# A change to a kernel

A Trainium2 kernel in Tile. Each change is traced through the code before it is run; then its result is given, and at the end why.

## The reference

~~~python
import numpy as np
import jax
import jax.numpy as jnp
def _softmax(x, axis=-1):
    return jax.nn.softmax(x, axis=axis)
def _gelu(x):
    return jax.nn.gelu(x, approximate=True)
def _silu(x):
    return jax.nn.silu(x)
def _sigmoid(x):
    return jax.nn.sigmoid(x)
def _layernorm(x, axis=-1, eps=1e-05):
    m = jnp.mean(x, axis=axis, keepdims=True)
    v = jnp.var(x, axis=axis, keepdims=True)
    return (x - m) / jnp.sqrt(v + eps)
def _scatter_add(tgt, idx, src, axis=0):
    return tgt.at[idx].add(src)
def _segment_sum(src, seg, n):
    return jax.ops.segment_sum(src, seg, n)
kernel_name = 'mk_gnn_preln_d1_gnn_r8_98e71b'
def setup_inputs(seed: int=0):
    np.random.seed(seed)
    _w = jnp.asarray
    def _rec_inputs():
        import jax
        import jax.numpy as jnp
        _gk = jax.random.key(seed)
        x = -0.0005121 + 1.001 * jax.random.normal(jax.random.fold_in(_gk, 1), (12500, 64), jnp.float32)
        _s = jax.random.randint(jax.random.fold_in(_gk, 2), (100000,), 0, 12500, jnp.int32)
        _d = jax.random.randint(jax.random.fold_in(_gk, 3), (100000,), 0, 12500, jnp.int32)
        _loop = jnp.arange(12500, dtype=jnp.int32)
        src = jnp.concatenate([_s, _d, _loop])
        dst = jnp.concatenate([_d, _s, _loop])
        _o = jnp.argsort(dst, stable=True)
        src = src[_o]
        dst = dst[_o]
        edge_weight1 = jax.random.uniform(jax.random.fold_in(_gk, 12), (212500, 1), jnp.float32, 0.0, 0.999999)
        return (x, src, dst, edge_weight1)
    x, src, dst, edge_weight1 = _rec_inputs()
    def _L0_gnn_setup():
        import jax, jax.numpy as jnp
        import numpy as np
        N_NODES = 6250
        N_EDGES = 100000
        NODE_NF = 64
        HIDDEN_NF = 128
        def _linear_params(key, fan_in, fan_out):
            kw, kb = jax.random.split(key)
            bound = 1.0 / np.sqrt(fan_in)
            W = jax.random.uniform(kw, (fan_in, fan_out), minval=-bound, maxval=bound, dtype=jnp.float32)
            b = jax.random.uniform(kb, (fan_out,), minval=-bound, maxval=bound, dtype=jnp.float32)
            return (W, b)
        key = jax.random.key(seed)
        ks = jax.random.split(key, 8)
        h = jax.random.normal(ks[0], (N_NODES, NODE_NF), dtype=jnp.float32)
        row = jax.random.randint(ks[1], (N_EDGES,), 0, N_NODES)
        col = jax.random.randint(ks[2], (N_EDGES,), 0, N_NODES)
        dist = jax.random.uniform(ks[3], (N_EDGES, 1), dtype=jnp.float32)
        eW1, eb1 = _linear_params(ks[4], 2 * NODE_NF + 1, HIDDEN_NF)
        eW2, eb2 = _linear_params(ks[5], HIDDEN_NF, HIDDEN_NF)
        nW1, nb1 = _linear_params(ks[6], HIDDEN_NF + NODE_NF, HIDDEN_NF)
        nW2, nb2 = _linear_params(ks[7], HIDDEN_NF, NODE_NF)
        return {'h': h, 'row': row, 'col': col, 'dist': dist, 'eW1': eW1, 'eb1': eb1, 'eW2': eW2, 'eb2': eb2, 'nW1': nW1, 'nb1': nb1, 'nW2': nW2, 'nb2': nb2}
    _L0_gnn_all = _L0_gnn_setup()
    _L0_gnn_in = {k: v for k, v in _L0_gnn_all.items() if k in ('eW1', 'eb1', 'eW2', 'eb2', 'nW1', 'nb1', 'nW2', 'nb2')}
    del _L0_gnn_all
    return {'x': x, 'src': src, 'dst': dst, 'edge_weight1': edge_weight1, 'L0_gnn_eW1': _L0_gnn_in['eW1'], 'L0_gnn_eb1': _L0_gnn_in['eb1'], 'L0_gnn_eW2': _L0_gnn_in['eW2'], 'L0_gnn_eb2': _L0_gnn_in['eb2'], 'L0_gnn_nW1': _L0_gnn_in['nW1'], 'L0_gnn_nb1': _L0_gnn_in['nb1'], 'L0_gnn_nW2': _L0_gnn_in['nW2'], 'L0_gnn_nb2': _L0_gnn_in['nb2']}
def reference(x, src, dst, edge_weight1, L0_gnn_eW1, L0_gnn_eb1, L0_gnn_eW2, L0_gnn_eb2, L0_gnn_nW1, L0_gnn_nb1, L0_gnn_nW2, L0_gnn_nb2):
    import jax
    import jax.numpy as jnp
    def _L0_gnn_ref(h, row, col, dist, eW1, eb1, eW2, eb2, nW1, nb1, nW2, nb2):
        import jax, jax.numpy as jnp
        import numpy as np
        N_NODES = 6250
        N_EDGES = 100000
        NODE_NF = 64
        HIDDEN_NF = 128
        def _linear_params(key, fan_in, fan_out):
            kw, kb = jax.random.split(key)
            bound = 1.0 / np.sqrt(fan_in)
            W = jax.random.uniform(kw, (fan_in, fan_out), minval=-bound, maxval=bound, dtype=jnp.float32)
            b = jax.random.uniform(kb, (fan_out,), minval=-bound, maxval=bound, dtype=jnp.float32)
            return (W, b)
        edge_in = jnp.concatenate([h[row], h[col], dist], axis=1)
        e = jax.nn.silu(edge_in @ eW1 + eb1)
        e = jax.nn.silu(e @ eW2 + eb2)
        agg = jax.ops.segment_sum(e, row, num_segments=h.shape[0])
        node_in = jnp.concatenate([h, agg], axis=1)
        out = jax.nn.silu(node_in @ nW1 + nb1) @ nW2 + nb2
        return out
    h = jnp.maximum(_layernorm(x, axis=-1), 0.0)
    x = x + _L0_gnn_ref(h, src, dst, edge_weight1, L0_gnn_eW1, L0_gnn_eb1, L0_gnn_eW2, L0_gnn_eb2, L0_gnn_nW1, L0_gnn_nb1, L0_gnn_nW2, L0_gnn_nb2)
    return x
_drawn_inputs = setup_inputs
def setup_inputs(seed=0):
    import zlib
    import numpy as np
    out = dict(_drawn_inputs(seed))
    spreads = {}
    factors = {'edge_weight1': 43.543, 'L0_gnn_eb1': 2.706, 'L0_gnn_nb1': 4.602}
    for name, (base, spread) in spreads.items():
        noise = np.random.default_rng([zlib.crc32(name.encode()), seed]).standard_normal(out[name].shape)
        drawn = base * np.exp(spread * noise) if base else spread * noise
        out[name] = jnp.asarray(drawn.astype(out[name].dtype))
    for name, factor in factors.items():
        out[name] = (out[name] * factor).astype(out[name].dtype)
    return out
~~~

## The kernel

This version passes the check below. Parts that the changes do not touch are left out, as marked.

~~~python
import itertools
from contextlib import ExitStack
import concourse.bass as bass
import concourse.tile as tile
from concourse import mybir
from concourse._compat import with_exitstack
from concourse.masks import make_identity
F32 = mybir.dt.float32
F32R = mybir.dt.float32r
F16 = mybir.dt.float16
BF16 = mybir.dt.bfloat16
I32 = mybir.dt.int32
AF = mybir.ActivationFunctionType
OP = mybir.AluOpType
AX = mybir.AxisListType
PSUM = bass.MemoryType.PSUM
DRAM = bass.MemoryType.DRAM
P = 128
L = 125
WL = 60
STEP = 25
SPAN = 3 * STEP + WL
# ... lines 23 to 26 left out
TB = BLK // P
PAIR = 2 * BLK
G = 4
W = 144
EPS = 1e-5
LEVELS = [(1, 18, 0), (1, 32, 0), (2, 57, 32), (2, 79, 96), (2, 100, 96), (2, 121, 128), (1, 133, 64), (1, 144, 64)]
LEVELS += [(1, 158, 32), (1, 168, 64), (1, 178, 96), (1, 188, 96), (1, 199, 64), (1, 208, 96)]
ENDS = [P * sum(n for n, _, _ in LEVELS[: w + 1]) for w in range(len(LEVELS))]
SURE = [end - spare for end, (_, _, spare) in zip(ENDS, LEVELS)]
ROWS = ENDS[-1]
CAP = ROWS // P
FIRST = 4
# ... lines 39 to 45 stand in the diff
def halves(ap):
    return ap.bitcast(F32R)
@with_exitstack
def tile_gnn(ctx: ExitStack, tc: tile.TileContext, x, src, dst, ew, eW1, eb1, eW2, eb2, nW1, nb1, nW2, nb2, out):
    nc = tc.nc
    N, D = x.shape
    H = eW2.shape[0]
    E = src.shape[0]
    assert D == 64 and H == P and N % L == 0
    NB = N // L
# ... lines 56 to 60 left out
    work = ExitStack()
    work.enter_context(
# ... lines 63 to 66 left out
    const = ctx.enter_context(tc.tile_pool(name="const", bufs=1))
    dram = ctx.enter_context(tc.tile_pool(name="dram", bufs=1, space=DRAM))
    q = dram.tile([(NB * CAP + 1) * P, W], F32, name="q")
    zeros = const.tile([ZP, P * G * W // ZP], F32, name="zeros")
    nc.gpsimd.memset(zeros, 0.0)
    quads = q[: NB * ROWS, :].rearrange("(b s) w -> b (s w)", s=G * ROWS)
    fills = [
        (w, B, r)
        for w, (_, _, spare) in enumerate(LEVELS)
        for r in range(SURE[w], ENDS[w], P)
        for B in range(0, NB // G, ZB)
    ]
    ready_at = {w: FILL0 + FILL_EACH * i + FILL_LATE for i, (w, _, _) in enumerate(fills)}
    filled = {w: [] for w in ready_at}
    def fill(w, B, r):
        part = quads[B : B + ZB, r * G * W : min(r + P, ENDS[w]) * G * W].rearrange("b (r n) -> r b n", r=ZP)
        i = nc.scalar.dma_start(part, zeros[:, None, : part.shape[-1]].to_broadcast(list(part.shape))).ins
        for group in ("rows", "loads"):
            tc.declare_no_dep(i, group=group, reason="rows of ranks that lie before the empty slots")
        tc.add_to_no_dep_group(f"fills{w}", i)
        filled[w].append(i.name)
    def rows16(dma, to, of):
        for part in (slice(0, 112), slice(112, L)):
            dma(to[part], of[part])
    CH = 12
    NE, EARLY, FIRST_PAIRS = 16, 30, 3
    x_rows = x.rearrange("(l b) d -> l b d", b=NB)
    feeding, listing = ExitStack(), ExitStack()
    fp = feeding.enter_context(tc.tile_pool(name="fp", bufs=3, side="right"))
    fp1 = feeding.enter_context(tc.tile_pool(name="fp1", bufs=1, side="right"))
    lp = listing.enter_context(tc.tile_pool(name="lists", bufs=1, side="right"))
    xss = [fp1.tile([P, CH, D], F32, name=f"xs{i}") for i in range(3)]
    x0 = lp.tile([P, NE, D], F32, name="x0")
    srcR = lp.tile([NP, PAIR], I32, name="srcR")
    NT = -(-NP // HB)
    dstR = lp.tile([P, NT, 2, HALF], I32, name="dstR")
    sf, t = (lp.tile([NP, PAIR], F32, name=n) for n in ("sf", "t"))
    f = lp.tile([P, NT, 2, HALF], F32, name="f")
    lo = lp.tile([P, NT, 2], F32, name="lo")
    ewR, ewH = (lp.tile([NP, PAIR], F32, name=n) for n in ("ewR", "ewH"))
    ident = const.tile([P, P], F32, name="ident")
# ... lines 108 to 116 stand in the diff
    for a in range(2):
        half = slice(a * D, (a + 1) * D)
        nc.gpsimd.dma_start(w1[half, :, :], eW1[: 2 * D, :].rearrange("(s k) f -> k s f", s=2))
    NW = 3
    wins = [const.tile([P, 2, 2, 2, H], F32, name=f"win{i}") for i in range(NW)]
    sels = [const.tile([P, P], BF16, name=f"sel{i}") for i in range(NW)]
    nc.gpsimd.memset(wins[0], 0.0)
    nc.gpsimd.memset(srcR[96:NP, LAST:], N)
    nc.gpsimd.memset(ewR[96:NP, LAST:], 0.0)
# ... lines 126 to 153 left out
    three = lp.tile([3, H], F32, name="three")
    three2 = lp.tile([3, 2, H], F32, name="three2")
    ew0 = lp.tile([2 * 2, HALF], F32, name="ew0")
    ew0s = [lp.tile([2 * 2, HALF], F32, name=f"ew0{i}") for i in range(2)]
    nc.scalar.dma_start(three[0:2, :], rows_of(eW1[2 * D : 2 * D + 1, :], 2))
# ... lines 159 to 163 left out
    ones = const.tile([1, P], F32, name="ones")
    nc.vector.memset(ones, 1.0)
    warm = const.tile([1, 1], F32, name="warm")
    nc.scalar.activation(warm, ones[:, 0:1], AF.Sqrt)
    none = const.tile([P, NB], BF16, name="none")
    bad = const.tile([P, 2], F32, name="bad")
    part, part1, same, plus = (const.tile([P, 1], F32, name=n) for n in ("part", "part1", "same", "plus"))
    flag_i = const.tile([1, 1], I32, name="flag_i")
    row = const.tile([P, 2], F32, name="row")
    extras = [const.tile([P, 2, HALF], F32, name=f"extra{i}") for i in range(2)]
# ... lines 174 to 180 stand in the diff
        nc.scalar.copy(extra, plus[:, :, None].to_broadcast([P, 2, HALF]))
    nc.vector.memset(none, 0.0)
    nc.vector.tensor_copy(part, part_i)
    nc.vector.tensor_scalar(plus, part, HB - 0.5, None, op0=OP.is_gt)
    nc.vector.scalar_tensor_tensor(same, plus, -float(HB), part, op0=OP.mult, op1=OP.add)
    nc.vector.tensor_copy(row[:, 0:1], same)
    nc.vector.tensor_scalar(row[:, 1:2], plus, float(STEP), None, op0=OP.mult)
    nc.vector.tensor_scalar(plus, same, float(WL + 2), None, op0=OP.is_equal)
    nc.vector.scalar_tensor_tensor(same, plus, -1e6, same, op0=OP.mult, op1=OP.add)
    extra_row(extras[0])
    nc.vector.tensor_scalar(before, diff, 0.5, float(G), op0=OP.is_gt, op1=OP.mult)
    def tables():
# ... lines 193 to 199 stand in the diff
        yield
        nc.vector.tensor_scalar(since, diff, 0.5, float(G), op0=OP.is_lt, op1=OP.mult)
        nc.vector.memset(earlier, 0.0)
        for j in range(1, TB):
            nc.vector.memset(earlier[:, j, :j], float(G))
        nc.vector.memset(bad, 0.0)
        nc.vector.tensor_scalar(part1, part, 1.0, None, op0=OP.add)
        yield
    ta = dram.tile([P * NB, 2 * H], F32, name="ta")
    tb = dram.tile([P * NB, 2 * H], F32, name="tb")
    ews = dram.tile([2, NP, 2, 2, HALF], F32, name="ews")
    rowsD = const.tile([P, NT, 2, HALF], BF16, name="rowsD")
    tb0 = dram.tile([P * NE, 2 * H], F32, name="tb0")
    tb00 = dram.tile([P * G, 2 * H], F32, name="tb00")
    ta_buckets, tb_buckets = (t.rearrange("(l b) f -> l b f", b=NB) for t in (ta, tb))
    def product(s, hr, ps, tag, to):
        abs_ = []
        for a in range(2):
# ... lines 218 to 236 stand in the diff
    base_i = const.tile([1, NT * HB], I32, name="base_i")
    def last_rows_of(win):
        for a in range(2):
            at = a * HB + WL
            nc.gpsimd.dma_start(win[at : at + 3, :, a], three2[:, None].to_broadcast([3, 2, 2, H]))
    for xs in xss:
        nc.gpsimd.memset(xs, 0.0)
    w2 = const.tile([P, H], F32, name="w2")
    w1g = const.tile([P, H], F32, name="w1g")
    w2n = const.tile([P, D], F32, name="w2n")
    nb1c = const.tile([P, 1], F32, name="nb1c")
    nb2b = const.tile([P, D], F32, name="nb2b")
    b2f = const.tile([P, G, H], F32, name="b2f")
    eb2r = b2f[0:1, 0, :]
    def later_weights():
        nc.sync.dma_start(b2f[0:1], bass.AP(tensor=eb2.tensor, offset=eb2.offset, ap=[[0, 1], [0, G], [1, H]]))
        nc.sync.dma_start(w2, eW2)
        nc.sync.dma_start(w1g, nW1[D:, :])
# ... lines 255 to 257 left out
        for a in range(2):
            nc.sync.dma_start(w1n[a * D : (a + 1) * D, :], nW1[:D, :])
    out_rows = out.rearrange("(l b) d -> l b d", b=NB)
    def nodes_in(B, sb):
        b = B * G
        xr = sb.tile([L, G, D], F32, name="xr")
        rows16(nc.sync.dma_start, xr, x_rows[:, b : b + G, :])
        nc.gpsimd.tensor_tensor(xr, xr, nb2b[:L, None, :].to_broadcast([L, G, D]), op=OP.add)
        zo = sb.tile([P, G * L], F32, name="zo")
        nc.sync.dma_start(zo, own[:, B, :])
        return xr, zo
    def nodes(B, xr, zo, ps, sb, tag, bank=None, then=()):
        b = B * G
        sums = aggT[:, b : b + G, :].rearrange("p t l -> p (t l)")
        zs = sb.tile([P, G, L], F32, name="zs")
        zsv = zs.rearrange("p t l -> p (t l)")
        if bank is not None:
            nc.tensor.matmul(bank, w1g, sums, start=False, stop=True, skip_group_check=True)
            nc.scalar.activation(zsv, bank, AF.Silu, bias=nb1c)
        else:
            z = ps.tile([P, G * L], F32, name="z", tag=tag)
            nc.tensor.matmul(z, w1g, sums, start=True, stop=True)
            nc.vector.tensor_tensor(zo, z, zo, op=OP.add)
            nc.scalar.activation(zsv, zo, AF.Silu, bias=nb1c)
        yield
        o = ps.tile([L, G, D], F32, name="o", tag=tag)
# ... lines 284 to 286 left out
        os_ = sb.tile([L, G, D], F32, name="os")
# ... lines 288 to 293 left out
    ld = ctx.enter_context(tc.tile_pool(name="ld", bufs=3))
    wk = ctx.enter_context(tc.tile_pool(name="wk", bufs=2))
    cnt = ctx.enter_context(tc.tile_pool(name="cnt", bufs=1))
    qsp = ctx.enter_context(tc.tile_pool(name="qs", bufs=8))
    top = ctx.enter_context(tc.tile_pool(name="to", bufs=6))
    with work:
        mm = work.enter_context(tc.tile_pool(name="mm", bufs=4, space=PSUM))
        p2p = work.enter_context(tc.tile_pool(name="p2", bufs=2, space=PSUM))
        sgp = work.enter_context(tc.tile_pool(name="sg", bufs=1, space=PSUM))
        misc = sgp.tile([P, G * P], F32, name="misc")
        upto, numbers, spots = misc[:, :NB], misc[:, NB : 2 * NB], misc[:, 2 * NB : 2 * NB + L]
        bank = misc[:, : G * L]
        nc.tensor.matmul(misc, before, none[:, 0:1].to_broadcast([P, G * P]), start=True, stop=True)
        def zones():
# ... lines 308 to 310 left out
            yield from zone_steps()
            nc.vector.tensor_copy(upto, zone)
            yield
        def zone_steps():
            nc.vector.tensor_scalar(zone, nodes1[:, :NB], -(0.5 + G / 2), 1.0 / G, op0=OP.add, op1=OP.mult)
            nc.vector.tensor_scalar(zone, zone, float(3 * 2**22), None, op0=OP.add)
            nc.vector.tensor_scalar(zone, zone, -float(3 * 2**22), None, op0=OP.add)
            nc.vector.scalar_tensor_tensor(zone, zone, float(ROWS * G - G), numbers, op0=OP.mult, op1=OP.add)
# ... lines 319 to 321 left out
        needed = [min(w for w, (_, end, _) in enumerate(LEVELS) if s < end) for s in range(nblocks)]
# ... lines 323 to 329 left out
        def spread(s):
            if s < nblocks:
                p, g = s // 2, s % 2
                bc = mm.tile([P, HALF], F32, name="bc", tag="mm")
                nc.tensor.matmul(bc, sels[p % NW], rowsD[:, p // HB, g], start=True, stop=True)
                lists[s] = bc
        def load(s, rows=True):
            if s < nblocks:
# ... lines 338 to 342 left out
                assert s < EARLY or len(done_b) == NB // G
                if g == 0:
                    of = identb[:, p % HB :: HB][:, :, None].to_broadcast([P, 2, HB])
                    nc.scalar.copy(sels[p % NW].rearrange("p (a m) -> p a m", a=2), of)
                    at = nc.sync.value_load(base_i[:, p : p + 1], min_val=0, max_val=end - SPAN)
                    for a in range(2):
                        rows = table[bass.ds(at, SPAN), :]
                        of = [[2 * H, WL], [4 * STEP * H, 2], [1, 2 * H]]
                        of = bass.AP(tensor=rows.tensor, offset=rows.offset + 2 * a * STEP * H, ap=of)
                        nc.sync.dma_start(win[a * HB : a * HB + WL, :, a].rearrange("p g k h -> p g (k h)"), of)
                blk[s] = [win[:, g], ld.tile([P, HALF], F32, name="pick")]
            if rows:
                load_rows(s + 1)
        def count(s):
            if s >= nblocks:
                return
            for _ in before_count.pop(s, ()):
                pass
# ... lines 361 to 398 left out
            nc.vector.tensor_tensor(terms[:, :, :NB], oh, upto[:, None, :].to_broadcast([P, TB, NB]), op=OP.mult)
            rank = wk.tile([P, TB], F32, name="rank")
            nc.vector.tensor_reduce(rank, terms, AX.X, OP.add)
            to = top.tile([P, TB], I32, name="to")
            nc.vector.tensor_scalar(to[:, : -(-n // P)], rank[:, : -(-n // P)], float(NB * ROWS), None, op0=OP.min)
            ranked[s] = to
            yield
        def counted(s):
            nc.tensor.matmul(upto, since, summed.pop(s), start=False, stop=True, skip_group_check=True)
            limits = [(SURE[w] + 0.1, OP.is_gt) for w in ready_at if s + 1 == ready_at[w]]
            closed = s + 1 == nblocks or needed[s + 1] != needed[s]
            if closed:
                limits.append((SURE[needed[s]] - 0.1, OP.is_lt))
            if s + 1 == nblocks:
                limits.append((ROWS + 0.1, OP.is_gt))
            for limit, op in limits:
                u = wk.tile([1, NB + 1], F32, name="u")
                nc.vector.tensor_tensor(u[:, :NB], upto[:1], zone[:1], op=OP.subtract)
# ... lines 417 to 421 left out
        def flagged():
            s = wk.tile([P, 1], F32, name="s")
            nc.vector.tensor_tensor(s, bad[:, 0:1], bad[:, 1:2], op=OP.add)
            turned_ = mm.tile([1, P], F32, name="turned", tag="mm")
            nc.tensor.transpose(turned_, s, ident)
# ... lines 427 to 429 left out
        def send(s):
            p, g = s // 2, s % 2
            win, pick = blk.pop(s)
# ... lines 433 to 435 left out
            to = ranked.pop(s)
            places = locE[:, g * TB : (g + 1) * TB, p].rearrange("p (a i t) -> p i t a", a=2, i=2)
            for i in range(2):
                mine = [(t, k) for t, k in enumerate(two) if t // 2 == i]
                qp = mm.tile([P, 2, 2, H], F32, name="qp", tag="mm")
                for t, k in mine:
                    for v in range(2):
                        nc.tensor.matmul(
                            qp[:, t % 2, :k],
                            halves(pick[:, t * P : (t + 1) * P]),
                            halves(win[:, :k, v]),
# ... lines 447 to 450 left out
                same = [(slice(0, 2), 2)] if mine == [(2 * i, 2), (2 * i + 1, 2)] else [
                    (slice(t % 2, t % 2 + 1), k) for t, k in mine
                ]
                for ts, k in same:
                    nc.scalar.copy(qs[:, ts, :k, :H], qp[:, ts, :k, :])
                for ts, k in same:
                    at = places[:, i, ts, :k]
                    nc.scalar.copy(qs[:, ts, :k, H:], at[:, :, :, None].to_broadcast(list(at.shape) + [W - H]))
                for a in range(2):
                    for t in range(2 * i, 2 * i + 2):
# ... lines 461 to 464 left out
                        ins = nc.gpsimd.indirect_dma_start(
                            out=q[:],
                            out_offset=bass.IndirectOffsetOnAxis(ap=to[:k, j : j + 1], axis=0),
# ... lines 468 to 470 left out
                        tc.declare_no_dep(ins, group="rows", reason="each edge has a row of its own")
# ... lines 472 to 477 left out
                        tc.add_to_no_dep_group("rows", ins)
                        tc.add_to_no_dep_group(f"rows{needed[s]}", ins)
# ... lines 480 to 482 left out
        def send_all(s0, s1):
            for s in range(s0, s1):
                load(s + 2, s != 1)
                i, rest = divmod(s - FILL0, FILL_EACH)
                if rest == 0 and 0 <= i < len(fills):
                    fill(*fills[i])
                if s == 0:
                    for _ in send(s):
                        pass
                for j, _ in enumerate(itertools.zip_longest(send(s) if s else (), count(s + 1))):
# ... lines 493 to 495 left out
                    pending[needed[s]] -= j == PIECES - 1
# ... lines 497 to 500 left out
        batches = [(w, B, n) for w, (n, _, _) in enumerate(LEVELS) for B in range(NB // G)]
        steps = [(w, B, n, g) for w, B, n in batches for g in range(n)]
        PIECES = 1 + TB // G
        pending = [needed.count(w) for w in range(len(LEVELS))]
        batch, st, fetched = {}, {}, []
        final = (len(LEVELS) - 1) * (NB // G)
        most = max(n for _, _, n in batches)
        def fetch(i):
            if i >= len(batches):
                return
            c, B, n = batches[i]
            assert not any(pending[: c + 1])
            at = B * G * ROWS + G * (ENDS[c] - n * P)
            qt = ld2.tile([P, G * most, W], F32, name="qt")
            ins = nc.sync.dma_start(
                qt[:, : G * n, :].rearrange("p j w -> p (j w)"),
                q[at : at + G * n * P, :].rearrange("(p j) w -> p (j w)", p=P),
            ).ins
            for later in range(c + 1, len(LEVELS)):
                tc.declare_no_dep(ins, group=f"rows{later}", reason="these ranks were full before")
            tc.add_manual_dep(ins, last_rows[LEVELS[c][1] - 1].name, AFTER)
            tc.add_to_no_dep_group("loads", ins)
            batch[c, B] = [qt, None, None]
        def fetch_a(i):
# ... lines 525 to 535 stand in the diff
        def s_turn(k):
            tops = st[k]["one"].rearrange("p g l -> p (g l)").bitcast(BF16)
            lr = mm.tile([L, G, P], F32, name="lr", tag="mm")
            for t in range(G):
                nc.tensor.matmul(lr[:, t, :], tops[:, 2 * t * L + 1 : 2 * (t + 1) * L : 2], identb, start=True, stop=True)
            st[k]["lr"] = lr
        def s_one_t(k):
            oneT = wk.tile([L, G, P], F32, name="oneT")
            nc.scalar.copy(halves(oneT), st[k].pop("lr"))
# ... lines 545 to 550 stand in the diff
                nc.tensor.matmul(
                    pt[:, t, :], qt[:, j, :H], ident, is_transpose=True, start=t == 0, stop=False, skip_group_check=True
                )
            for b, same in itertools.groupby(range(G), lambda t: tiles[t][1]):
                same = list(same)
                cols = slice(same[0], same[-1] + 1)
                for i in range(2):
                    nc.tensor.matmul(
                        pt[:, cols, :],
                        halves(a[:L, b, i * H : (i + 1) * H]),
                        halves(oneT[:, cols, :]),
                        start=False,
                        stop=i == 1,
                        skip_group_check=True,
# ... lines 565 to 568 left out
            c, B, n, g = steps[k]
            if c == len(LEVELS) - 1:
                node_in[B] = nodes_in(B, ndp[0])
            if g == n - 1:
                i = c * (NB // G) + B
                while len(fetched) <= i + NQ and (len(fetched) < final or i + 3 >= final):
                    fetched.append(0)
                    fetch(len(fetched) - 1)
                fetch_a(c * (NB // G) + B + NA)
        def s_one(k):
            (qt, _, _), tiles = of(k)
            c, B, n, g = steps[k]
            wide = [P, G // n, n, L]
            loc = qt[:, : G * n, H : H + 1].rearrange("p (j b) w -> p b j w", b=G)
            one = ones_.tile([P, G, L], F32, name="one")
# ... lines 584 to 590 left out
        def s_bias(k):
            p2 = p2p.tile([P, G, H], F32, name="p2")
            nc.scalar.copy(p2, b2f)
            st[k]["p2"] = p2
        def s_p2(k):
            e1, p2 = st[k].pop("e1"), st[k].pop("p2")
            for t in range(G):
                nc.tensor.matmul(
                    p2[:, t, :], e1[:, t, :], w2, start=False, stop=t == G - 1, skip_group_check=True
# ... lines 600 to 603 left out
        def s_seg(k):
            c, B, n, g = steps[k]
            item, tiles = of(k)
            if g == 0:
                item[2] = sgp.tile([P, G, L], F32, name="seg")
            e2, one = st[k].pop("e2"), st[k].pop("one")
            for t, (j, b) in enumerate(tiles):
                nc.tensor.matmul(item[2][:, b, :], e2[:, t, :], one[:, t, :], start=j < G, stop=j >= G * (n - 1))
        def s_add(k):
            c, B, n, g = steps[k]
            if g < n - 1:
                return
            v = aggT[:, B * G : B * G + G, :]
            seg = batch.pop((c, B))[2]
# ... lines 618 to 621 left out
            if c == len(LEVELS) - 1:
                if B == 0:
                    nc.vector.tensor_copy(bank, node_in[0][1])
                then = [lambda: node_in[B + 1][1]] if B + 1 < NB // G else []
                tails.append(nodes(B, *node_in[B], mm, ndp[1], "mm", bank, then))
# ... lines 627 to 630 left out
        hooks = sum(1 for s in turn if s is None)
        def norm(xs, n):
            xs = xs[:, :n, :]
            wide = [P, n, D]
            mean = fp.tile([P, NE], F32, name="mean")[:, :n]
            nc.vector.tensor_reduce(mean, xs, AX.X, OP.add)
            nc.vector.tensor_scalar(mean, mean, 1.0 / D, None, op0=OP.mult)
            cen = fp1.tile([P, CH, D], F32, name="cen")[:, :n]
            nc.vector.tensor_tensor(cen, xs, mean[:, :, None].to_broadcast(wide), op=OP.subtract)
            nc.scalar.activation(xs, cen, AF.Square)
            yield
            var = fp.tile([P, NE], F32, name="var")[:, :n]
            nc.vector.tensor_reduce(var, xs, AX.X, OP.add)
            nc.vector.tensor_scalar(var, var, 1.0 / D, EPS, op0=OP.mult, op1=OP.add)
# ... lines 645 to 647 left out
            nc.vector.scalar_tensor_tensor(xs, cen, 0.0, var[:, :, None].to_broadcast(wide), op0=OP.max, op1=OP.mult)
            yield
        def turned(xs, g):
            ht = mm.tile([P, G // 2, P], F32, name="ht", tag="mm")
            for i in range(G // 2):
                nc.tensor.transpose(
                    ht[:, i, :], xs[:, g + 2 * i : g + 2 * i + 2, :].rearrange("p j d -> p (j d)"), ident
                )
            hr = fp.tile([P, G // 2, P], F32, name="hr")
            nc.scalar.copy(hr, ht)
            return hr
# ... lines 659 to 666 stand in the diff
            for to in ([tb00.rearrange("(p j) f -> p j f", j=G)] if g == 0 else []) + [rows]:
                nc.sync.dma_start(to, got.rearrange("p g k h -> p g (k h)"))
            yield
        def loaded(b0, n, xs):
            for part_ in (slice(0, 112), slice(112, L)):
                nc.sync.dma_start(xs[part_, :n, :], x_rows[part_, b0 : b0 + n, :])
            yield
        def normed(b0, n, xs):
            yield from norm(xs, n)
            yield
            ready.add(b0)
        def products(b0, g, xs):
            assert b0 in ready
# ... lines 680 to 700 stand in the diff
            yield
        def turns(todo, width):
            todo, doing = [x if type(x) is tuple else (None, x) for x in todo], []
            while todo or doing:
                if todo and len(doing) < width and (todo[0][0] is None or todo[0][0] in ready):
                    doing.append(todo.pop(0)[1])
                for d in list(doing):
                    if next(d, 0) == 0:
                        doing.remove(d)
                    else:
                        yield
        lim = lp.tile([P, NT], F32, name="lim")
        more = lp.tile([P, 1], F32, name="more")
        def limits():
            nc.vector.memset(lim, float(NB * P - SPAN))
            nc.vector.tensor_scalar(
                lim[:, 0:1], row[:, 0:1], EARLY / 2 - 0.5, float((NB - NE) * P), op0=OP.is_gt, op1=OP.mult
            )
            nc.vector.tensor_scalar(
                more, row[:, 0:1], FIRST_PAIRS - 0.5, float((NE - G) * P), op0=OP.is_gt, op1=OP.mult
            )
            nc.vector.scalar_tensor_tensor(lim[:, 0:1], lim[:, 0:1], float(G * P - SPAN), more, op0=OP.add, op1=OP.add)
        def destinations(T):
            firstf = fp.tile([P, 1], F32, name="firstf")
            nc.scalar.copy(firstf, dstR[:, T, 0, 0:1])
            first = mm.tile([P, 1], F32, name="first", tag="mm")
            nc.tensor.matmul(first, twice, firstf, start=True, stop=True)
            yield
            base = fp.tile([P, 1], F32, name="base")
            nc.vector.tensor_tensor(base, first, lim[:, T : T + 1], op=OP.min)
            lot = mm.tile([1, P], F32, name="lot", tag="mm")
            nc.tensor.transpose(lot, base, ident)
# ... lines 733 to 735 left out
            nc.scalar.copy(base_i[:, T * HB : (T + 1) * HB], lot[:, :HB])
            yield
            nc.scalar.copy(f[:, T], dstR[:, T])
            yield
            nc.vector.tensor_tensor(rowsD[:, T], f[:, T], lo[:, T, :, None].to_broadcast([P, 2, HALF]), op=OP.subtract)
            yield
        def sources(h):
            of = slice(h * BLK, (h + 1) * BLK)
            nc.scalar.copy(sf[:, of], srcR[:, of])
            yield
            nc.vector.tensor_scalar(t[:, of], sf[:, of], 0.5 - NB / 2, 1.0 / NB, op0=OP.add, op1=OP.mult)
# ... lines 747 to 749 left out
            nc.vector.scalar_tensor_tensor(sf[:, of], t[:, of], -float(NB), sf[:, of], op0=OP.mult, op1=OP.add)
            yield
            for v, to in ((t, locE), (sf, bkt)):
                for k0 in range(h * TB, (h + 1) * TB, 4):
                    tr = mm.tile([P, 4, NP], F32, name="tr", tag="mm")
                    for k in range(4):
                        nc.tensor.transpose(tr[:, k, :], v[:, (k0 + k) * P : (k0 + k + 1) * P], ident[:NP, :NP])
                    nc.scalar.add(to[:, k0 : k0 + 4, :], tr, 1.0 if to is locE else 0.0)
                    yield
        def first_weights():
            nc.scalar.copy(halves(ew0s[0]), ew0)
            yield
            nc.vector.tensor_tensor(ew0s[1], ew0, ew0s[0], op=OP.subtract)
# ... lines 763 to 765 left out
        def edge_weights():
            nc.vector.tensor_tensor(ewR, ewR, ewH, op=OP.subtract)
# ... lines 768 to 772 left out
        def checks():
            ends = lp.tile([P, 2, 2 * NT], F32, name="ends")
            fv, low = f.rearrange("p t g e -> p (t g) e"), lo.rearrange("p t g -> p (t g)")
            for i, (op, sign, limit) in enumerate(((OP.max, 1.0, WL - 0.5), (OP.min, -1.0, 0.5))):
                for j in range(2 * NT):
                    nc.vector.tensor_reduce(ends[:, i, j : j + 1], fv[:, j : j + 1, :], AX.X, op)
                    yield
                nc.vector.tensor_tensor(ends[:, i, :], ends[:, i, :], low, op=OP.subtract)
                nc.vector.tensor_scalar(ends[:, i, :], ends[:, i, :], sign, limit, op0=OP.mult, op1=OP.is_gt)
                yield
            nc.vector.tensor_reduce(bad[:, 0:1], ends.rearrange("p i g -> p (i g)"), AX.X, OP.max)
            yield
        def groups():
            starts = list(range(0, NB, CH))
            size = lambda b0: min(CH, NB - b0)
            of = [(b0, size(b0), xss[i % len(xss)]) for i, b0 in enumerate(starts)]
            todo = [loaded(*of[0]), loaded(*of[1]), normed(*of[0])]
            for i, b0 in enumerate(starts):
                if i + 2 < len(starts):
                    todo.append((b0, loaded(*of[i + 2])))
                todo += [(b0, products(b0, g, of[i][2])) for g in range(0, size(b0), G)]
# ... lines 794 to 800 stand in the diff
            made = [first_rows(g) for g in range(0, NE, G)]
            before_count = {1: src1, 2: edge_weights()}
            firstw = first_weights()
            consts, zone_ = tables(), zones()
            next(rows_)
            next(consts)
            next(lists_)
            limits()
            next(rows_)
            next(firstw)
            next(lists_)
            next(rows_)
            next(lists_)
            next(src0)
            next(made[0])
            next(lists_)
            nc.vector.tensor_copy(halves(three2[:, 0, :]), three)
# ... lines 818 to 824 stand in the diff
            load(1, rows=False)
            load_sources(1)
            for part_ in (lists_, zone_, zone_, zone_):
                next(part_)
            for _ in src0:
                pass
            extra_row(extras[1])
            count0 = count(0)
            next(count0)
            next(consts)
            for _ in count0:
                pass
# ... lines 837 to 843 stand in the diff
                    nc.scalar.copy(halves(ewH), ewR)
                    load_x0(G, NE)
                    load_destinations(1)
# ... lines 847 to 853 stand in the diff
                nc.tensor.matmul(p2, ones, b2f[0:1], start=True, stop=True)
# ... lines 855 to 860 stand in the diff
        ndp = []
        pieces = send_all(2 * FIRST, nblocks)
        LEAD = 3 * PIECES
        total = PIECES * (nblocks - 2 * FIRST)
        goal_of = lambda w: min(PIECES * (LEVELS[w][1] - 2 * FIRST) + LEAD, total)
        for done in range(1, goal_of(0) + 1):
            next(pieces)
            for _ in range(3):
                next(feed, None)
        for i in range(NQ):
            fetch(i)
            fetched.append(i)
# ... lines 873 to 876 left out
        for w in range(1, len(LEVELS)):
            start = w * (NB // G) - (NQ if w < len(LEVELS) - 1 else 3)
            by = sum(x[2] for x in batches[: start + 1]) - 2
            marks.append((hooks * (by - first), goal_of(w)))
        opens = [PIECES * (end - 2 * FIRST) for _, end, _ in LEVELS]
        now = PLAN_FETCH
        sent_by = {n + 1: PLAN_SENT * (n + 1 - opens[0]) for n in range(done)}
        sent = sent_by[done]
        at = 0
        ending = [(s_add, -2), (s_seg, -1), None, None, (s_add, -1), None, None]
        for k in range(first, len(steps) + 1):
# ... lines 888 to 894 stand in the diff
                    goal = n0 + (n1 - n0) * (at + 1 - t0) / max(t1 - t0, 1)
                    if ndp:
                        goal = n1 if at + 1 == t1 else n0
                    while done < total and (done + 1 <= goal + 0.001 or ndp and sent - now < PLAN_AHEAD):
                        next(pieces, None)
                        done += 1
                        now = max(now + PLAN_PIECE, sent - PLAN_ROOM)
# ... lines 902 to 907 stand in the diff
                            for name, bufs in (("nd_in", NQ + 1), ("nd", 3)):
                                ndp.append(work.enter_context(tc.tile_pool(name=name, bufs=bufs, side="right")))
                    if tails and next(tails[0], 0) == 0:
                        tails.pop(0)
                else:
                    f, ahead = s
                    if 0 <= k + ahead < len(steps):
                        f(k + ahead)
        for t in tails:
            for _ in t:
                pass
    flag = nc.values_load(flag_i[0:1, 0:1], min_val=0, max_val=1000)
    with tc.If(flag > 0):
        general_sums(tc, N, E, NB, H, src, dst, ew, ta, tb, aggT, eW1[2 * D : 2 * D + 1, :], eb1, w2, ident, ones, eb2r, part)
        with tc.tile_pool(name="fin", bufs=2) as fin, tc.tile_pool(name="fps", bufs=4, space=PSUM) as fps:
            for B in range(NB // G):
                for _ in nodes(B, *nodes_in(B, fin), fps, fin, "fps"):
                    pass
def general_sums(tc, N, E, NB, H, src, dst, ew, ta, tb, aggT, w1d_row, eb1, w2, ident, ones, eb2r, part):
# ... lines 927 to 929 left out
    with ExitStack() as ctx:
        gd = ctx.enter_context(tc.tile_pool(name="gd", bufs=1, space=DRAM))
        gc = ctx.enter_context(tc.tile_pool(name="gc", bufs=1))
        gw = ctx.enter_context(tc.tile_pool(name="gw", bufs=1))
        gp = ctx.enter_context(tc.tile_pool(name="gp", bufs=1, space=PSUM))
# ... lines 935 to 944 left out
        diff = gc.tile([P, P], I32, name="diff")
        nc.gpsimd.iota(diff, pattern=[[1, P]], base=0, channel_multiplier=-1)
        before = gc.tile([P, P], F32, name="before")
        nc.vector.tensor_scalar(before, diff, 0.0, None, op0=OP.is_lt)
        spare = gc.tile([P, 1], F32, name="spare")
        nc.vector.tensor_scalar(spare, part, float(N), None, op0=OP.add)
        def tile_of(at, n):
            col = lambda v: v[bass.ds(at, n)].rearrange("(p o) -> p o", o=1)
            si = gw.tile([P, 1], I32, name="si")
            nc.sync.dma_start(si[:n], col(src))
            di = gw.tile([P, 1], I32, name="di")
# ... lines 956 to 959 left out
            nc.vector.tensor_scalar(pre[:n], w1d[:n], w[:n], None, op0=OP.mult)
            nc.vector.tensor_tensor(pre[:n], pre[:n], eb1b[:n], op=OP.add)
            for k, (idx, table) in enumerate(((si, ta[:]), (di, tb[:]))):
                got = gw.tile([P, 2 * H], F32, name=f"got{k}")
                nc.gpsimd.indirect_dma_start(
                    out=got[:n],
# ... lines 966 to 969 left out
                nc.vector.tensor_tensor(got[:n, :H], got[:n, :H], got[:n, H:], op=OP.add)
                nc.vector.tensor_tensor(pre[:n], pre[:n], got[:n, :H], op=OP.add)
# ... lines 972 to 974 left out
            nc.tensor.transpose(srow[:n, :n], sf[:n].to_broadcast([n, n]), ident[:n, :n])
# ... lines 976 to 978 left out
            nc.vector.tensor_tensor(scr[:n, :n], same[:n, :n], before[:n, :n], op=OP.mult)
            off = gw.tile([P, 1], F32, name="off")
            nc.vector.tensor_reduce(off[:n], scr[:n, :n], AX.X, OP.max)
            to = gw.tile([P, 1], F32, name="gto")
            nc.vector.tensor_tensor(to[:n], spare[:n], sf[:n], op=OP.subtract)
            nc.vector.tensor_tensor(to[:n], to[:n], off[:n], op=OP.mult)
            ti = gw.tile([P, 1], I32, name="gti")
            nc.vector.tensor_tensor(ti[:n], to[:n], sf[:n], op=OP.add)
            pt = gp.tile([P, P], F32, name="gpt")
            nc.tensor.transpose(pt[:, :n], pre[:n], ident[:n, :n])
# ... lines 989 to 998 left out
            nc.scalar.copy(add[:n], ps[:n])
# ... lines 1000 to 1010 left out
        for b in range(NB):
            sb = gw.tile([L, H], F32, name="sb")
            nc.sync.dma_start(sb, sums[: NB * L, :].rearrange("(l b) d -> l b d", b=NB)[:, b, :])
            tp = gp.tile([P, L], F32, name="tp")
            nc.tensor.transpose(tp, sb, ident[:L, :L])
            nc.scalar.copy(aggT[:, b, :], tp)
# ... lines 1017 to 1021 left out
def kernel(**inputs):
# ... lines 1023 to 1025 left out
    from concourse import mybir as _mybir
    from concourse.bass_utils import run_bass_kernel_spmd as _run
    nc = _bacc.Bacc("TRN2", target_bir_lowering=False, num_devices=1)
    arrays, args = {}, []
    for name in _INS:
        a = _np.ascontiguousarray(inputs[name])
        arrays[f"in_{name}_dram"] = a
        args.append(nc.dram_tensor(f"in_{name}_dram", a.shape, _mybir.dt.from_np(a.dtype), kind="ExternalInput").ap())
    for i, (shape, dtype) in enumerate(_OUTS):
        dt = _mybir.dt.from_np(_np.dtype(dtype))
        args.append(nc.dram_tensor(f"out_{i}_dram", shape, dt, kind="ExternalOutput").ap())
# ... lines 1037 to 1040 left out
~~~

## The check

Each version is built for the chip and then run in the instruction-level simulator with its race detector on. The run must end, and the outputs must be finite and agree with the reference within bounds. A version can fail by a data race, a semaphore race, a deadlock, NaN or inf, wrong values, a read of memory that it has not written, or a refusal by the build. The simulator fills memory that was never written with NaN and refuses most reads of bytes that still belong to an earlier tile. Tile gives a tile its slot at its first write; tiles of one tag take their slots in the order in which the code first writes them, while other ready work may be reordered; a deadlock over slots is found when the kernel is built.

## Change 1, to the kernel above

~~~diff
--- before.py
+++ after.py
@@ -39,7 +39,7 @@
 ZP, ZB = 96, 5
 FILL0, FILL_EACH, FILL_LATE = 22, 2, 8
 PLAN_STEP, PLAN_PIECE, PLAN_SENT, PLAN_FETCH = {1: 3.4, 2: 2.95}, 0.55, 3.4, 8.0
-PLAN_AHEAD, PLAN_ROOM = 30.0, 36.0
+PLAN_AHEAD, PLAN_ROOM, PLAN_FIRST = 30.0, 36.0, (2.6, 0.0)
 AFTER = mybir.DependencyInfo(mybir.DependencyClass.Sync, mybir.DependencyReason.DATA)
 def rows_of(ap, parts):
     return bass.AP(tensor=ap.tensor, offset=ap.offset, ap=[[0, parts], [1, ap.shape[-1]]])
@@ -108,9 +108,9 @@
     make_identity(nc, ident)
     part_i = const.tile([P, 1], I32, name="part_i")
     nc.gpsimd.iota(part_i, pattern=[[0, 1]], base=0, channel_multiplier=1)
-    nodes_i = const.tile([P, L], I32, name="nodes_i")
+    nodes_i = lp.tile([P, L], I32, name="nodes_i")
     nc.gpsimd.iota(nodes_i, pattern=[[1, L]], base=1, channel_multiplier=0)
-    diff = const.tile([P, P], I32, name="diff")
+    diff = lp.tile([P, P], I32, name="diff")
     nc.gpsimd.iota(diff, pattern=[[1, P]], base=0, channel_multiplier=-1)
     w1 = const.tile([P, 2, H], F32, name="w1")
     w1n = const.tile([P, H], F32, name="w1n")
@@ -174,7 +174,6 @@
     twice = lp.tile([P, P], F32, name="twice")
     nodes1 = const.tile([P, L], F32, name="nodes1")
     zone = const.tile([P, NB], F32, name="zone")
-    less = const.tile([P, P], F32, name="less")
     identb, before, since = (const.tile([P, P], BF16, name=n) for n in ("identb", "before", "since"))
     earlier = const.tile([P, TB, TB], BF16, name="earlier")
     def extra_row(extra):
@@ -193,7 +192,6 @@
         nc.vector.tensor_copy(
             twice.rearrange("k (a m) -> k a m", a=2), ident[:, None, :HB].to_broadcast([P, 2, HB])
         )
-        nc.vector.tensor_scalar(halves(less), ident, -1.0, None, op0=OP.mult)
         yield
         nc.vector.tensor_copy(identb, ident)
         nc.vector.tensor_copy(nodes1, nodes_i)
@@ -218,19 +216,15 @@
             half = slice(a * D, (a + 1) * D)
             ab = ps.tile([P, G // 2, H], F32, name="ab", tag=tag)
             for i in range(G // 2):
-                nc.tensor.matmul(
-                    ab[:, i], hr[half, i, :], w1[half, s, :], start=i == 0, stop=False, skip_group_check=True
-                )
+                nc.tensor.matmul(ab[:, i], hr[half, i, :], w1[half, s, :], start=True, stop=True)
             abs_.append(ab)
         to = to.rearrange("l (i a) k h -> l a k i h", a=2)
         for a in range(2):
             nc.scalar.copy(halves(to[:, a, 0]), abs_[a])
+        yield
         for a in range(2):
-            nc.tensor.matmul(
-                abs_[a], halves(less), halves(to[:, a, 0]), start=False, stop=True, skip_group_check=True
-            )
-        for a in range(2):
-            nc.scalar.copy(halves(to[:, a, 1]), abs_[a])
+            nc.vector.tensor_tensor(halves(to[:, a, 1]), abs_[a], to[:, a, 0], op=OP.subtract)
+    hd = dram.tile([P, NB // 2, P], F32, name="hd")
     own = dram.tile([P, NB // G, G * L], F32, name="own")
     bkt = const.tile([P, 2 * TB, NP], BF16, name="bkt")
     locE = const.tile([P, 2 * TB, NP], BF16, name="locE")
@@ -525,11 +519,34 @@
             if i >= len(batches):
                 return
             c, B, n = batches[i]
-            while B not in done_a:
+            a = lda.tile([P, G, 2 * H], F32, name="a")
+            if c == 0:
+                making[B] = made_a(B, a)
+                next(making[B])
+            else:
+                nc.sync.dma_start(a, ta_buckets[:, B * G : B * G + G])
+            batch[c, B][1] = a
+        making = {}
+        def made_a(B, a):
+            while B not in done_b:
                 next(feed)
-            a = lda.tile([P, G, 2 * H], F32, name="a")
-            nc.sync.dma_start(a, ta_buckets[:, B * G : B * G + G])
-            batch[c, B][1] = a
+            hr = late.tile([P, G // 2, P], F32, name="hrl")
+            nc.sync.dma_start(hr, hd[:, B * G // 2 : (B + 1) * G // 2, :])
+            for _ in range(3):
+                yield
+            yield from product(0, hr, mm, "mm", a.rearrange("p g (k h) -> p g k h", k=2))
+            yield
+            nc.sync.dma_start(ta_buckets[:, B * G : B * G + G], a)
+            zo = [mm.tile([P, G // 2, L], F32, name="zo", tag="mm") for _ in range(2)]
+            for h in range(2):
+                half = slice(h * D, (h + 1) * D)
+                nc.tensor.matmul(zo[h], w1n[half, :], hr[half, :, :L], start=True, stop=True)
+            zos = late1.tile([P, G * L], F32, name="zos")
+            for h in range(2):
+                nc.scalar.copy(zos.rearrange("p (i a l) -> p i a l", a=2, l=L)[:, :, h], zo[h])
+            yield
+            nc.sync.dma_start(own[:, B, :], zos)
+            yield
         def of(k):
             c, B, n, g = steps[k]
             return batch[c, B], [((g * G + t) % n * G + (g * G + t) // n, (g * G + t) // n) for t in range(G)]
@@ -545,6 +562,9 @@
             st[k]["oneT"] = oneT
         def s_pt(k):
             (qt, a, _), tiles = of(k)
+            c, B, _, _ = steps[k]
+            for _ in making.pop(B, ()) if c == 0 else ():
+                pass
             oneT = st[k].pop("oneT")
             pt = mm.tile([P, G, P], F32, name="pt", tag="mm")
             for t, (j, _) in enumerate(tiles):
@@ -659,8 +679,8 @@
         def first_rows(g):
             hr = turned(x0, g)
             yield
-            got = fp.tile([P, G, 2, H], F32, name="got", tag="rows")
-            product(1, hr, mm, "mm", got)
+            got = fp.tile([P, G, 2, H], F32, name="got")
+            yield from product(1, hr, mm, "mm", got)
             yield
             j0, j1 = (0, G) if g == 0 else (G, NE)
             rows = tb0[j0 * P : j1 * P, :].rearrange("(p j) f -> p j f", j=j1 - j0)[:, g - j0 : g - j0 + G, :]
@@ -680,21 +700,9 @@
             b = b0 + g
             hr = turned(xs, g)
             yield
-            rows_a = fp.tile([P, G, 2, H], F32, name="rows_a", tag="rows")
-            product(0, hr, mm, "mm", rows_a)
-            zos = fp1.tile([P, G * L], F32, name=f"zos{b // G % 2}")
-            zo = [mm.tile([P, G // 2, L], F32, name="zo", tag="mm") for _ in range(2)]
-            for a in range(2):
-                half = slice(a * D, (a + 1) * D)
-                nc.tensor.matmul(zo[a], w1n[half, :], hr[half, :, :L], start=True, stop=True)
-            for a in range(2):
-                nc.scalar.copy(zos.rearrange("p (i a l) -> p i a l", a=2, l=L)[:, :, a], zo[a])
-            yield
-            nc.sync.dma_start(own[:, b // G, :], zos)
-            nc.sync.dma_start(ta_buckets[:, b : b + G, :], rows_a.rearrange("p g k h -> p g (k h)"))
-            done_a.append(b // G)
-            got = fp.tile([P, G, 2, H], F32, name="got", tag="rows")
-            product(1, hr, mm, "mm", got)
+            nc.sync.dma_start(hd[:, b // 2 : (b + G) // 2, :], hr)
+            got = fp.tile([P, G, 2, H], F32, name="got")
+            yield from product(1, hr, mm, "mm", got)
             yield
             nc.sync.dma_start(tb_buckets[:, b : b + G, :], got.rearrange("p g k h -> p g (k h)"))
             done_b.append(b // G)
@@ -794,7 +802,7 @@
                 if i + 1 < len(starts):
                     todo.insert(len(todo) - size(b0) // G + 1, normed(*of[i + 1]))
             return todo
-        done_a, done_b, ready = [], [], set()
+        done_b, ready = [], set()
         with listing:
             todo = groups()
             lists_, rows_, src0, src1 = destinations(0), norm(x0[:, :G], G), sources(0), sources(1)
@@ -818,7 +826,7 @@
             nc.vector.tensor_tensor(three2[:, 1, :], three, three2[:, 0, :], op=OP.subtract)
             for win in wins:
                 last_rows_of(win)
-            for part_ in (src0, made[0], firstw, src0, consts, made[0]):
+            for part_ in (src0, made[0], firstw, made[0], made[0], src0, consts):
                 next(part_)
             load(0)
             load_rows(0)
@@ -837,7 +845,7 @@
             next(src1)
             rest = turns(todo[2:], 3)
             feed = itertools.chain(norm(x0[:, G:], NE - G), turns(made[1:], 2), destinations(1))
-            feed = itertools.chain(feed, itertools.islice(rest, 36), checks(), rest)
+            feed = itertools.chain(feed, itertools.islice(rest, 24), checks(), rest)
             for i, _ in enumerate(send_all(0, 2 * FIRST)):
                 if i == 0:
                     load_weights()
@@ -847,7 +855,7 @@
                     for part_ in todo[:2]:
                         list(part_)
                     later_weights()
-                for _ in range(0 if i < PIECES else 1 if i < 2 * PIECES else 2 if i < 3 * PIECES else 4):
+                for _ in range(0 if i < PIECES else 1 if i < 2 * PIECES else 3):
                     next(feed, None)
             for _ in range(2):
                 p2 = p2p.tile([P, G, H], F32, name="p2")
@@ -855,6 +863,8 @@
                 nc.scalar.copy(b2f, p2)
         aggp = ctx.enter_context(tc.tile_pool(name="aggp", bufs=1))
         aggT = aggp.tile([P, NB, L], F32, name="aggT")
+        late = work.enter_context(tc.tile_pool(name="late", bufs=3))
+        late1 = work.enter_context(tc.tile_pool(name="late1", bufs=1))
         ld2 = work.enter_context(tc.tile_pool(name="ld2", bufs=NQ))
         lda = work.enter_context(tc.tile_pool(name="lda", bufs=NA))
         ones_ = work.enter_context(tc.tile_pool(name="ones", bufs=NO))
@@ -888,7 +898,7 @@
             for s in turn if k < len(steps) else ending:
                 if s is None:
                     w, _, n, g = steps[min(max(k, 0), len(steps) - 1)]
-                    now = max(now, sent_by[opens[w]] + PLAN_FETCH) + PLAN_STEP[n] / hooks
+                    now = max(now, sent_by[opens[w]] + PLAN_FETCH) + (PLAN_STEP[n] + PLAN_FIRST[w > 0]) / hooks
                     while len(marks) > 1 and at >= marks[1][0]:
                         marks.pop(0)
                     (t0, n0), (t1, n1) = (marks * 2)[:2]
@@ -902,6 +912,9 @@
                         sent = max(sent, now) + PLAN_SENT
                         sent_by[done] = sent
                     at += 1
+                    for B in list(making):
+                        if next(making[B], 0) == 0:
+                            making.pop(B)
                     for _ in range(2):
                         if not ndp and next(feed, 0) == 0:
                             feeding.close()
~~~

### Trace

1. Diff in order.
- Constants: `PLAN_FIRST` is added to the planning clock.
- `nodes_i` and `diff` move from `const` to `lp`. `less` is removed.
- `product` becomes a generator. Each matmul starts its own group, and the low half comes from a Vector subtract.
- New DRAM tile `hd`, [128, 50, 128].
- `fetch_a` builds `a` for level 0 through `made_a`, which uses tags hrl (3 slots), `zos` (1 slot) and mm, and writes `ta` and `own`.
- `s_pt` drains `making`.
- `first_rows` and `products` use tag got. `products` writes `hd` and no longer writes `ta` or `own`. `done_a` is removed.
- The start order of generators, `islice` 36→24 and the feed rates change. Pools `late` and `late1` are new. The hook advances `making`.

2. Sizes. N=12500 and L=125 give NB=100, so 25 groups B. `LEVELS` ends at 208 blocks. The `send` loops (two i, two t, two a) give TB=8, so PIECES=3. HALF is 512, and NP=104 gives NT=2.

3. Is `product` right with two starts in one bank? `ab` is [128, 2, 128] fp32, 1 KiB in one bank. The second `start=True` clears written bits of the bank, not data, as the Trainium skill's PSUM page states. Nothing accumulates on `ab[:, 0]` afterwards, so its data stands. The two values of `a` use rows 0-63 and 64-127 but separate tiles, hence separate banks.

4. The subtract: `nc.vector.tensor_tensor(halves(to[:, a, 1]), abs_[a], to[:, a, 0], op=OP.subtract)`. It has one PSUM input, one SBUF input and an SBUF output, all [128, 2, 128]. The VectorE limit is one PSUM tensor input, so this is legal. The value is ab minus its rounded high part, as the identity matmul with -1 gave. `less` had that one use.

5. Does every caller run the generator? `first_rows`, `products` and `made_a` all say `yield from`. `first_rows` now has four segments: turned, product matmuls and copy, subtract, DMAs. `made[0]` is advanced once, then three times in the tuple, so `tb00` and `tb0` are written before `load(0)`. `consts` still has its second advance before `load(0)`, so `identb` exists.

6. Are `tb0` rows of other groups written before pair 3 reads them? `load(6)` runs at s=4, before body i=12. The new nexts are 1 each for i=3..5 and 3 each for i=6..11, which is 21. `norm` takes 3 (three `next(rows_)` finish it before `made[0]`), and three `first_rows` take 4 each, 12. That is 15 ≤ 21, so they are written.

7. `checks()` calls `lp.tile` and reads `f` and `lo`: the `lp.tile` call must come before `listing` closes, and it is safest if all of it finishes by then. Feed yields before its end: 3 + 12 + 5 for `destinations(1)` (five `next(lists_)` bring `rowsD`) + 24 + 11 (2·(4+1)+1) = 55. The nexts available over 24 pieces are 3 + 18·3 = 57. It fits by two. One unprinted yield is inferred in each of `norm` and `destinations`, from the number of nexts the start code uses.

8. Is `tb` complete before block 30 loads? `rest` has 25·4 for products, 7 for loaded and 9·4 for normed, 143. The full feed is 3+12+5+11+143 = 174. Nexts by `goal_of(0)` = 3·10+9 = 39 pieces: 57 + 117 = 174. Block 30 is loaded at piece 60, later, so `len(done_b) == NB // G` holds.

9. `hd` contents. Write: `hd[:, b // 2 : (b + G) // 2, :]`. Read: `hd[:, B * G // 2 : (B + 1) * G // 2, :]`. B=0 gives 0:2, B=12 gives 24:26, B=24 gives 48:50. The `while B not in done_b` loop puts the write first in code, and Tile then orders the DRAM accesses. `hr` is written over all 128 rows and columns, because `xss` is memset beyond row 125.

10. `a` in level 0. `product(0, ...)` writes both k for all four buckets before `s_pt` uses it, since `making.pop(B, ())` is drained before `pt` is first written. If a hook already exhausted the generator, the pop gives an empty tuple.

11. `ta` and `own` readers. Level 1, B=0 fetches `ta` NA batches ahead of batch 25, while B=0 was drained at `s_pt(0)`. Level 1, B=24 comes 25 batches after its writer. `own` is read only at the last level, and the general path comes after everything. All 25 level-0 generators are drained by `s_pt`; the rearranges for `own` match the old ones.

12. Slot cycles in mm (4). In lockstep, three `made_a` write six `ab` tiles. The fifth needs `abs_[0]` of the first, freed by a subtract later in code. That subtract reads only the results of its matmul and the scalar copy, already placed, so likely no cycle forms. The same reasoning covers three interleaved `products`, with `got` at 3 slots for width 3.

13. `hrl` has 3 slots. Would four generators in lockstep deadlock? `ab` of the fourth would need `hrl` freed by `zo` of the first, and that `zo` takes its mm slot after the fourth's `ab`: a cycle. It needs four outstanding at once, so NA≥4 in the opening fetches. NA and those fetch lines are not printed; nothing printed shows four. Later on, a generator's `zo` comes on the sixth further hook, and fetches come once per batch.

14. `zos` has one slot. The second generator's copies wait for the first's `own` DMA, later in code. That DMA reads only what its own copies wrote, so it likely proceeds.

15. Tag `a` at the level boundary. The level-1 DMA for batch 25 comes after the first write of batch 24. Batch 25 then waits for an older tile, whose `s_pt` does not depend on 25. No cycle.

16. `nodes_i` and `diff` in `lp`: the printed users are `before`, `tables` and `zones`, all run inside `listing`. Pool order on the right side is kept.

17. Space. During listing: const −1524, lp +1012, fp1 −4000. In the main phase with feeding open: −1524 −4000 +3072 +2000 = −452. After feeding closes, const and late give +3548 against the `nd` pools, whose count NQ is not printed, so the total cannot be formed.

18. Weighing. The riskiest new access is `a` of level 0, which `s_pt` reads; it is closed by draining `making` before `pt`. What remains possible is the `hrl` cycle if NA is above 3, and space for the `nd` pools. No printed line leads to either, so the forecast is a pass.

Verdict before the run: it passes the check (chance of passing: 82 in 100).

### Result

The version passed the check. It also gave the right result on a Trainium2 chip.

## Why change 1 passed

A near version produced NaN or inf:

~~~text
NonfiniteError: tb00_168 has 30720 nan elements, 100%
~~~

From that version to this one:

~~~diff
--- before.py
+++ after.py
@@ -827,5 +827,5 @@
             for win in wins:
                 last_rows_of(win)
-            for part_ in (src0, made[0], firstw, src0, consts, made[0]):
+            for part_ in (src0, made[0], firstw, made[0], made[0], src0, consts):
                 next(part_)
             load(0)
~~~

The place most easily broken is the start order. `product` became a generator, so `first_rows` now yields four times: after `turned`, inside `product`, after `product`, and after its DMAs. Its writes to `tb00` and `tb0` therefore come on the fourth advance, where the old code reached them on the third. `load(0)` follows the tuple and copies from the early table into `win`. The line that keeps it right is `for part_ in (src0, made[0], firstw, made[0], made[0], src0, consts):`. With the earlier `next(made[0])` it gives 1 + 3 = 4 advances.

The near version kept two entries, 1 + 2 = 3 advances, and stopped after the subtract. The first window load was then written in the program with no DMA into `tb00` at all, since the later feed takes only `made[1:]`. Tile orders accesses as the code traces them, so this read had no earlier writer, and never-written memory is NaN. The message fits: one window DMA reads `WL` = 60 by 2 by `2 * H` = 256 elements, which is 30720, all NaN in `tb00_168`. Likely this is the `load(0)` read, since the message names no instruction.

The rule comes from the code's yields and the stated checker behaviour. In the kernel before the change, `product` had no yield, so 1 + 2 advances reached the DMAs.

The trace in hindsight. The forecast was right. Step 5 decided it: it counted four segments and 1 + 3 advances, exactly what the near version lacks.

Step 13 is false in "a generator's `zo` comes on the sixth further hook": after the `next` in `fetch_a`, it is the fifth, unless `s_pt` drains it sooner. Step 16 is false in "the printed users are `before`, `tables` and `zones`": printed lines of `zones` use `nodes1`, and neither `nodes_i` nor `diff`.

Steps 6, 7 and 8 rest on inferred yields, steps 11, 13 and 15 on unprinted `NA` or fetch lines, and step 17 on unprinted `NQ`. The pass settles that the `hrl` slots form no cycle here and that space suffices. The value of `NA` is not printed, so the pass does not show what would happen with four generators outstanding.

To carry over. When a helper called inside a hand-stepped generator gains a yield, recount every explicit `next` up to the first read of what that generator writes, and check that the write falls before that read.
